# A change to a kernel

A Trainium2 kernel in raw Bass. Each change is traced through the code before it is run; then its result is given, and at the end why.

## The inputs

The reference program's inputs, by name, type and shape:

~~~text
L0_attn_x: float32 [4, 512, 512]
L0_attn_Wq: float32 [512, 2048]
L0_attn_Wk: float32 [512, 2048]
L0_attn_Wv: float32 [512, 2048]
L0_attn_Wa: float32 [512, 2048]
L0_attn_ba: float32 [2048]
L0_attn_Wb: float32 [512, 16]
L0_attn_bb: float32 [16]
L0_attn_Wg: float32 [512, 2048]
L0_attn_Wo: float32 [2048, 512]
L0_attn_cqw: float32 [2048, 1, 4]
L0_attn_cqb: float32 [2048]
L0_attn_ckw: float32 [2048, 1, 4]
L0_attn_ckb: float32 [2048]
L0_attn_cvw: float32 [2048, 1, 4]
L0_attn_cvb: float32 [2048]
L0_attn_ln_w: float32 [128]
L0_attn_ln_b: float32 [128]
L0_ffn_W_up: float32 [2048, 512]
L0_ffn_W_gate: float32 [2048, 512]
L0_ffn_W_down: float32 [512, 2048]
~~~

## The kernel

This version passes the check below. Parts that the changes do not touch are left out, as marked.

~~~python
import numpy as np
import concourse.bass as bass
from concourse import mybir
from contextlib import ExitStack
F32 = mybir.dt.float32
F32R = mybir.dt.float32r
ALU = mybir.AluOpType
ACT = mybir.ActivationFunctionType
AX = mybir.AxisListType
P = 128
B, S, HID = 4, 512, 512
NH, DV, KW = 16, 128, 4
E = 2048
HB = NH * B
CH = 32
NCH = S // CH
BL = 8
NBL = CH // BL
PAIRS = BL * (BL - 1) // 2
KT = HID // P
TOK = B * S
CT = B * CH
Z_MIN = -17.25
EPS = 1e-5
assert CT == P and DV == P
def fp32(ap):
    return ap.bitcast(F32)
class Mem:
    def __init__(self, nc, ctx, phase):
        self.nc, self.ctx, self.phase = nc, ctx, phase
    def sb(self, name, shape, dt=F32):
        return self.ctx.enter_context(self.nc.sbuf_tensor(f"{self.phase}_{name}", shape, dt))
    def ps(self, name):
        return self.ctx.enter_context(self.nc.psum_tensor(f"{self.phase}_{name}", [P, 512], F32))
    def sem(self, name):
        return self.ctx.enter_context(self.nc.semaphore(f"{self.phase}_{name}"))
def make_identity(nc, pool, ident, sem):
    nc.gpsimd.memset(ident[:, :], 0.0).then_inc(sem, 1)
    pool.wait_ge(sem, 1)
    nc.gpsimd.affine_select(out=ident[:, :], in_=ident[:, :], compare_op=ALU.not_equal, fill=1.0,
                            base=0, pattern=[[-1, P]], channel_multiplier=1).then_inc(sem, 1)
def projections(nc, x, w_mats, ba, wb, bb, conv_w, conv_b, scr):
    with ExitStack() as ctx:
        m = Mem(nc, ctx, "pa")
        ident = m.sb("ident", [P, P])
# ... lines 46 to 52 stand in the diff
        cv = [m.sb(f"cv{i}", [P, B, S]) for i in range(3)]
# ... lines 54 to 59 stand in the diff
        ba_sb = m.sb("ba_sb", [P, NH])
        bb_sb = m.sb("bb_sb", [NH, 1])
        beta = cv[0][0:NH, :, :]
        ps = [m.ps(f"ps{i}") for i in range(8)]
        s_const = m.sem("const")
        s_id = m.sem("id")
        s_x = [m.sem(f"x{i}") for i in range(4)]
        s_xt = m.sem("xt")
        s_xhi = m.sem("xhi")
        s_xlo = m.sem("xlo")
        s_wb = m.sem("wb")
        s_bp = m.sem("bp")
        s_beta = m.sem("beta")
        s_bst = m.sem("bst")
        s_bb = m.sem("bb")
        s_w = [m.sem(f"w{i}") for i in range(5)]
        s_whi = m.sem("whi")
        s_wlo = m.sem("wlo")
        s_mm = m.sem("mm")
        s_y = m.sem("y")
        s_zero = m.sem("zero")
        s_tap = m.sem("tap")
        s_silu = m.sem("silu")
        s_z = m.sem("z")
        s_exp = m.sem("exp")
        s_a = m.sem("a")
        s_ra = m.sem("ra")
        s_ng = m.sem("ng")
        s_g = m.sem("g")
        s_pr = m.sem("pr")
        s_vt = m.sem("vt")
        s_st = {n: m.sem(f"st_{n}") for n in ("q", "k", "ng", "vt", "A", "g", "r")}
        x_rows = x.rearrange("b (s p) d -> (b s) p d", p=P)
        NT = TOK // P
        w_dram = [w.rearrange("(k p) (h c) -> p h k c", p=P, c=P) for w in w_mats]
        st_dram = {n: scr[n].rearrange("n c h t -> c h n t") for n in outs}
        A, V, Q, K, G = range(5)
        YB = {V: 0, Q: 1, K: 0}
        CV = {V: 0, Q: 1, K: 2}
        PER_MAT = B
        TILES = 5 * PER_MAT
        bank = [ps[j % 5] for j in range(TILES)]
        N_PR = 21
# ... lines 103 to 114 stand in the diff
                    sp.dma_start(cbias[:, :, n], conv_b[n].rearrange("(h c) -> c h", c=P)).then_inc(s_const, 16)
# ... lines 116 to 124 stand in the diff
                             beta[:, b, :].rearrange("h (c t) -> h c t", t=CH)).then_inc(s_bst, 16)
            sp.wait_ge(s_bst, 16 * B)
            def weights(h):
                sp.wait_ge(s_wlo, 5 * h + 1)
                for mat in range(5):
                    sp.dma_start(w_in[:, mat, :, :], w_dram[mat][:, h, :, :]).then_inc(s_w[mat], 16)
            def head(h, first, left):
                if not first:
                    sp.wait_ge(s_st["ng"], 16 * h)
                sp.dma_start(outs["ng"][:, :, :, :].rearrange("p c b t -> p (c b t)"),
                             scr["beta"][h, :].partition_broadcast(P)).then_inc(s_bb, 16)
                def store(n):
                    sp.dma_start(st_dram[n][:, h, :, :], outs[n][:, :, :, :].rearrange("p n b t -> p n (b t)")).then_inc(s_st[n], 16)
                sp.wait_ge(s_ng, h + 1)
                store("ng")
                sp.wait_ge(s_pr, N_PR * (h + 1))
                store("A")
                for i in range(2):
                    sp.dma_start(scr["r"].rearrange("i n c h b k -> i c h n (b k)")[i, :, h, :, :],
                                 r_out[:, i, :, :, :].rearrange("p n b k -> p n (b k)")).then_inc(s_st["r"], 16)
                sp.wait_ge(s_vt, h + 1)
                store("vt")
                sp.wait_ge(s_silu, 3 * h + 2)
                store("q")
                if left >= 2:
                    weights(h + 2)
                sp.wait_ge(s_g, 4 * h + 8)
                store("g")
                sp.wait_ge(s_silu, 3 * h + 3)
                store("k")
            weights(1)
            head(0, True, NH - 1)
            with sp.Fori(1, NH - 2) as h:
                head(h, False, 2)
            head(NH - 2, False, 1)
            head(NH - 1, False, 0)
            for n in s_st:
                sp.wait_ge(s_st[n], (32 if n == "r" else 16) * NH)
# ... lines 163 to 169 stand in the diff
            at = lambda t, i: t[:, :, :].rearrange("p b (c n i) -> p i b c n", n=NBL, i=BL)[:, i]
            to = lambda t, i: t[:, :, :, :].rearrange("p c b (n i) -> p i b c n", i=BL)[:, i]
            tA, tI = outs["A"], outs["vt"]
            rv = r_out[:, :, :, :, :].rearrange("p i c b n -> p i b c n")
            mid = BL // 2
            nc.gpsimd.memset(to(tA, mid - 1), 1.0)
            def head(h, first):
                n = [0]
                def step(ins):
                    n[0] += 1
                    ins.then_inc(s_pr, 1)
                    return n[0]
                def mul(out, in0, in1, after=None):
                    if after:
                        pool.wait_ge(s_pr, N_PR * h + after)
                    return step(nc.gpsimd.tensor_tensor(out, in0, in1, ALU.mult))
                pool.wait_ge(s_a, h + 1)
                if not first:
                    pool.wait_ge(s_st["vt"], 16 * h)
                k = mul(to(tI, 2), at(av, 3), at(av, 2))
                k = mul(to(tI, 1), to(tI, 2), at(av, 1), k)
                k = mul(to(tI, 0), to(tI, 1), at(av, 0), k)
                step(nc.gpsimd.memset(to(tI, mid), 1.0))
                step(nc.gpsimd.tensor_copy(to(tI, mid - 1), at(av, mid - 1)))
                pool.wait_ge(s_ra, h + 1)
                k = mul(to(tI, 6), at(ra, 4), at(ra, 5))
                k = mul(to(tI, 7), to(tI, 6), at(ra, 6), k)
                step(nc.gpsimd.tensor_copy(to(tI, 5), at(ra, 4)))
                if not first:
                    pool.wait_ge(s_st["A"], 16 * h)
                k = mul(to(tA, 1), at(ra, 3), at(ra, 2))
                step(nc.gpsimd.tensor_copy(to(tA, 2), at(ra, 3)))
                k = mul(to(tA, 0), to(tA, 1), at(ra, 1), k)
                step(nc.gpsimd.tensor_copy(to(tA, 4), at(av, 4)))
                k = mul(to(tA, 5), at(av, 4), at(av, 5))
                k = mul(to(tA, 6), to(tA, 5), at(av, 6), k)
                k = mul(to(tA, 7), to(tA, 6), at(av, 7), k)
                if not first:
                    pool.wait_ge(s_st["r"], 32 * h)
                mul(rv[:, 0, :, :, 1:], to(tA, 7)[:, :, :, :-1], to(tI, 0)[:, :, :, 1:], k)
                k = mul(rv[:, 0, :, 1:, 0:1], to(tA, 7)[:, :, :-1, NBL - 1:], to(tI, 0)[:, :, 1:, 0:1])
                for j in range(1, NBL):
                    before = rv[:, 1, :, :, j - 1:j] if j > 1 else rv[:, 0, :, :, 0:1]
                    k = mul(rv[:, 1, :, :, j:j + 1], before, rv[:, 0, :, :, j:j + 1], k)
                step(nc.gpsimd.tensor_copy(rv[:, 1, :, :, 0:1], rv[:, 0, :, :, 0:1]))
                assert n[0] == N_PR
            head(0, True)
            with pool.Fori(1, NH) as h:
                head(h, False)
        @block.scalar
# ... lines 220 to 237 stand in the diff
                def split(mat):
                    if more:
                        act.wait_ge(s_w[mat], 16 * h + 32)
                        act.wait_ge(s_mm, TILES * h + PER_MAT * (mat + 1))
                        split_hi(mat)
                def rows(mat):
                    if mat == V and not first:
                        act.wait_ge(s_tap, 12 * h)
                    if mat == K:
                        act.wait_ge(s_tap, 12 * h + KW)
                    for b in range(B):
                        act.wait_ge(s_mm, TILES * h + PER_MAT * mat + b + 1)
                        nc.scalar.activation(y[YB[mat]][:, b, KW - 1:], bank[PER_MAT * mat + b][:, :], ACT.Copy).then_inc(s_y, 1)
                    split(mat)
                def silu(mat, n=None):
                    act.wait_ge(s_tap, 12 * h + KW * (CV[mat] + 1))
                    src = cv[CV[mat]]
                    if n:
                        if not first:
                            act.wait_ge(s_st[n], 16 * h)
                        out = outs[n][:, :, :, :].rearrange("p c b t -> p b c t")
                        nc.scalar.activation(out, src[:, :, :].rearrange("p b (c t) -> p b c t", t=CH), ACT.Silu).then_inc(s_silu, 1)
                    else:
                        nc.scalar.activation(src[:, :, :], src[:, :, :], ACT.Silu).then_inc(s_silu, 1)
                act.wait_ge(s_z, 4 * h + 4)
                if not first:
                    act.wait_ge(s_pr, N_PR * h)
                    act.wait_ge(s_ng, h)
                nc.scalar.activation(ra[:, :, :], av[:, :, :], ACT.Exp, scale=-1.0).then_inc(s_exp, 1)
                act.wait_ge(s_exp, h + 1)
                nc.scalar.activation(av[:, :, :], av[:, :, :], ACT.Sigmoid).then_inc(s_a, 1)
                split(A)
                rows(V)
                rows(Q)
                silu(V)
                rows(K)
                silu(Q, "q")
                if not first:
                    act.wait_ge(s_st["g"], 16 * h)
                for b in range(B):
                    act.wait_ge(s_mm, TILES * h + PER_MAT * G + b + 1)
                    nc.scalar.activation(outs["g"][:, :, b, :], bank[PER_MAT * G + b][:, :].rearrange("p (c t) -> p c t", t=CH), ACT.Sigmoid).then_inc(s_g, 1)
                split(G)
                silu(K, "k")
            head(0, True, True)
            with act.Fori(1, NH - 1) as h:
                head(h, False, True)
            head(NH - 1, False, False)
        @block.tensor
# ... lines 287 to 297 stand in the diff
                passes = [(w_hi, x_hi), (w_hi, x_lo), (w_lo, x_hi)]
                for k in range(KT):
                    for n, (w, xx) in enumerate(passes):
                        last = nc.tensor.matmul(out, w[:, mat, k, :], xx[:, k, b * S:(b + 1) * S],
                                                start=(k == 0 and n == 0), stop=(k == KT - 1 and n == 2))
# ... lines 303 to 309 stand in the diff
                    pe.wait_ge(s_wlo, 5 * h + mat + 2)
                    for b in range(B):
                        j = PER_MAT * mat + b
                        before = j - 5
                        if before < 0 and j == 0:
                            if not first:
                                pe.wait_ge(s_y, 12 * h)
                        elif before < 0:
                            pe.wait_ge(s_g, 4 * h + j)
                        elif before < PER_MAT:
                            pe.wait_ge(s_z, 4 * h + before + 1)
                        else:
                            pe.wait_ge(s_y, 12 * h + before - PER_MAT + 1)
                        product(bank[j][:, :], mat, b).then_inc(s_mm, 1)
            head(0, True)
            with pe.Fori(1, NH) as h:
                head(h, False)
        @block.vector
# ... lines 328 to 342 stand in the diff
            dve.wait_ge(s_bst, 16 * B)
            tile = lambda t, b: t[:, b, :].rearrange("p (c t) -> p c t", t=CH)
            def scaled_v(h):
                dve.wait_ge(s_silu, 3 * h + 1)
                dve.wait_ge(s_pr, N_PR * (h + 1))
                for b in range(B):
                    out = outs["vt"][:, :, b, :]
                    last = nc.vector.scalar_tensor_tensor(out=out, in0=tile(cv[CV[V]], b), scalar=float(DV) ** 0.5, in1=out,
                                                          op0=ALU.mult, op1=ALU.mult)
                last.then_inc(s_vt, 1)
            def head(h, first, more):
                def split(mat):
                    if more:
                        dve.wait_ge(s_whi, 5 * h + mat + 7)
                        split_lo(mat)
                def taps_of(mat):
                    n = CV[mat]
                    dve.wait_ge(s_y, 12 * h + 4 * n + 4)
                    if not first:
                        dve.wait_ge(s_silu, 3 * h)
                        dve.wait_ge(s_vt, h)
                    if mat == V:
                        dve.wait_ge(s_zero, 3)
                    yy, out = y[YB[mat]], cv[n][:, :, :]
                    tap = lambda k: taps[:, bass.ds(h, 1), n, k:k + 1].rearrange("p a k -> p (a k)")
                    bias = cbias[:, bass.ds(h, 1), n:n + 1].rearrange("p a k -> p (a k)")
                    nc.vector.tensor_scalar(out, yy[:, :, KW - 1:], tap(KW - 1), bias, ALU.mult, ALU.add).then_inc(s_tap, 1)
                    for k in range(KW - 1):
                        dve.wait_ge(s_tap, 12 * h + KW * n + k + 1)
                        nc.vector.scalar_tensor_tensor(out=out, in0=yy[:, :, k:k + S], scalar=tap(k), in1=out,
                                                       op0=ALU.mult, op1=ALU.add).then_inc(s_tap, 1)
                    split(mat)
                for b in range(B):
                    dve.wait_ge(s_mm, TILES * h + PER_MAT * A + b + 1)
                    nc.vector.tensor_scalar(av[:, b, :], bank[PER_MAT * A + b][:, :], ba_sb[:, bass.ds(h, 1)], Z_MIN,
                                            ALU.add, ALU.max).then_inc(s_z, 1)
                dve.wait_ge(s_exp, h + 1)
                nc.vector.tensor_scalar(ra[:, :, :], ra[:, :, :], 1.0, None, ALU.add).then_inc(s_ra, 1)
                dve.wait_ge(s_ra, h + 1)
                dve.wait_ge(s_bb, 16 * h + 16)
                for b in range(B):
                    out = outs["ng"][:, :, b, :]
                    last = nc.vector.scalar_tensor_tensor(out=out, in0=tile(ra, b), scalar=-1.0 / DV, in1=out,
                                                          op0=ALU.mult, op1=ALU.mult)
                last.then_inc(s_ng, 1)
                split(A)
                taps_of(V)
                taps_of(Q)
                scaled_v(h)
                taps_of(K)
                split(G)
            head(0, True, True)
            with dve.Fori(1, NH - 1) as h:
                head(h, False, True)
            head(NH - 1, False, False)
def weight_views(mats):
    return [mats[0].rearrange("(n p) d -> p n d", p=P), mats[1].rearrange("(n p) d -> p n d", p=P),
            mats[2].rearrange("(n p) (m d) -> p n m d", p=P, d=HID)]
def weight_piece(views, i, j):
    return views[i][:, 4 * j:4 * j + 4, :] if i < 2 else views[i][:, j, :, :]
def recurrence(nc, scr, mats, part):
    GR = HB // 4
    off = [sum(BL - 1 - i for i in range(j)) for j in range(BL)]
    HALF, QUART = HB // 2, HB // 4
    with ExitStack() as ctx:
        m = Mem(nc, ctx, "pb")
        kq = [m.sb(f"kq{i}", [P, 2, HB, CH]) for i in range(2)]
        ng = m.sb("ng", [P, HB, CH])
        rr = [m.sb(f"rr{i}", [P, 2, HB, NBL]) for i in range(2)]
        vt = m.sb("vt", [P, HB, CH])
        W = m.sb("W", [P, HB, CH])
        O = [m.sb(f"O{i}", [P, HB, CH]) for i in range(2)]
        X = m.sb("X", [P, HB, CH])
        XT = m.sb("XT", [P, GR, P])
        KTr = m.sb("KT", [P, GR, P])
        Gm = m.sb("Gm", [P, GR, 2, 4, CH])
        mask = m.sb("mask", [P, 2, 4, CH])
        crow = m.sb("crow", [P, HALF, P])
        UT = m.sb("UT", [P, HB, P])
        gst = m.sb("gst", [CH, 2, 512])
# ... lines 423 to 425 left out
        ident = m.sb("ident", [P, P])
        warm = m.sb("warm", [P, 512], mybir.dt.bfloat16)
        ps = [m.ps(f"ps{i}") for i in range(8)]
        psT, psD, wx = ps[0:2], ps[2:6], ps[6:8]
# ... lines 430 to 448 left out
        s_w = m.sem("w")
        s_x = [m.sem(f"x{i}") for i in range(2)]
# ... lines 451 to 487 left out
        def _(sp):
# ... lines 489 to 502 left out
            def compact(c):
# ... lines 504 to 506 left out
                with nc.allow_non_contiguous_dma(reason="compaction to the pairs, once per chunk"):
# ... lines 508 to 523 left out
            def cycle(c, p, kind):
                at, at_d = T_START + T_CH * c, D_START + D_CH * c
                if kind != FIRST:
                    sp.wait_ge(s_x[1], solved(c - 1, 3))
# ... lines 528 to 544 left out
                sp.wait_ge(s_w, 2 * c + 2)
                load(vt[:, :, :], "vt", c + 1, s_vl)
                sp.wait_ge(s_gc, 16 * (BL - 1) * (c + 2))
                sp.wait_ge(s_x[1], solved(c, 0))
# ... lines 549 to 554 left out
                sp.wait_ge(s_x[1], solved(c, 1))
# ... lines 556 to 566 left out
                sp.wait_ge(s_x[1], solved(c, 2))
# ... lines 568 to 604 left out
        def _(pool):
            tt = nc.gpsimd.tensor_tensor
            make_identity(nc, pool, ident, s_id)
# ... lines 608 to 610 left out
            for hf in range(2):
                nc.gpsimd.memset(X[:, HALF * hf:HALF * (hf + 1), :], 0.0).then_inc(s_x[hf], 2)
# ... lines 613 to 696 left out
        def _(act):
            def copy_t(at, j, out, by=1):
                act.wait_ge(s_tp, at + j + 1)
                nc.scalar.activation(out, psT[j % 2][:, :].rearrange("p (g k) -> p g k", g=4), ACT.Copy).then_inc(s_te, by)
# ... lines 701 to 706 left out
            def copy_gram(at, t, j, c, fresh=False, by=1):
# ... lines 708 to 710 left out
                nc.scalar.activation(gst[:, j % 2, :], psT[t % 2][0:CH, :], ACT.Copy).then_inc(s_te, by)
            def copy_key(at, t, w, hf, j, by=1):
# ... lines 713 to 715 left out
                for a, steps in enumerate(window(w)):
                    part = slice(16 - (steps.stop - steps.start), 16)
                    last = nc.scalar.activation(Gm[:, g:g + 4, a, :, steps], src[:, :, 1 - a, :, part], ACT.Copy)
                last.then_inc(s_te, by)
            def copy_x(at, past, c, n, hf, between=None):
                act.wait_ge(s_x[hf], solved(c, n))
                nc.scalar.activation(X[:, HALF * hf:HALF * (hf + 1), BL * n:BL * (n + 1)], x_of[hf], ACT.Copy).then_inc(s_xc[hf], 1)
# ... lines 723 to 727 left out
            def cycle(c, lower, upper, p, kind):
# ... lines 729 to 762 left out
                nc.scalar.activation(ngx[:, :, :], ng[:, HALF:HB, CH // 2:CH], ACT.Copy).then_inc(s_ngx, 1)
# ... lines 764 to 784 left out
            for j in range(4):
                act.wait_ge(s_tp, 4 + j + 1)
                nc.scalar.activation(decay_rows[:, 4 * j:4 * j + 4, :], psT[j % 2][0:HB, :].rearrange("p (c v) -> p c v", c=4), ACT.Copy).then_inc(s_te, 1)
# ... lines 788 to 795 left out
        def _(pe):
# ... lines 797 to 806 left out
            def transposes(at, j, srcs, by=1):
                bank = bank_t(at, j)
                for q, src in enumerate(srcs):
                    last = nc.tensor.transpose(bank[:, q * P:(q + 1) * P], src, ident[:, :])
# ... lines 811 to 942 left out
            for j in range(NCH // 4):
                bank = bank_t(0, 4 + j)
                for q in range(4):
                    decays = all_decays[:, 4 * j + q, :].rearrange("p (h n) -> p h n", n=NBL)[:, :, NBL - 1]
                    last = nc.tensor.transpose(bank[0:HB, q * P:(q + 1) * P], decays, ident[:, :])
# ... lines 948 to 956 left out
        def _(dve):
# ... lines 958 to 971 left out
            def first_v(at, c, hf):
                dve.wait_ge(s_vl, 16 * c + 16)
                dve.wait_ge(s_de, at + D_S[4 * hf + 3] + 1 + 4)
                tt(w_of[hf], w_of[hf], vt[:, HALF * hf:HALF * (hf + 1), 0:BL], ALU.subtract).then_inc(s_w, 1)
            def solve(c, n, hf, early=0):
                k = turn(c, n, hf) + early
                if n == 0:
                    dve.wait_ge(s_w, 2 * c + hf + 1)
# ... lines 980 to 991 left out
                for t in range(BL - 1):
# ... lines 993 to 998 left out
                    for q, qs, hs in quarters:
                        dve.wait_ge(s_sv, 27 * k + 1 + 4 * t + q + 1)
                        done = s_sv if w > 1 else s_x[hf]
# ... lines 1002 to 1066 left out
def attention_out(nc, x, wo, ln_w, ln_b, scr, res, stat):
    with ExitStack() as ctx:
# ... lines 1069 to 1075 left out
        x_in = [m.sb(f"x_in{i}", [P, HID]) for i in range(2)]
# ... lines 1077 to 1083 left out
        ident = m.sb("ident", [P, P])
# ... lines 1085 to 1095 left out
        ps = [m.ps(f"ps{i}") for i in range(8)]
# ... lines 1097 to 1105 left out
        s_x = [m.sem(f"x{i}") for i in range(2)]
# ... lines 1107 to 1132 left out
        def _(sp):
# ... lines 1134 to 1136 left out
            def load_x(c, p):
                for b in range(B):
                    sp.dma_start(x_in[p][b * CH:(b + 1) * CH, :], x.rearrange("b (c t) d -> c b t d", t=CH)[c, b, :, :]).then_inc(s_x[p], 16)
            load(o_in[0], "o", 0, s_o[0])
            load(a_in[0], "A", 0, s_a[0])
# ... lines 1142 to 1149 left out
            load(a_in[0], "A", 2, s_a[0])
# ... lines 1151 to 1155 left out
            load(a_in[1], "A", 1, s_a[1])
# ... lines 1157 to 1163 left out
            load(a_in[1], "A", 3, s_a[1])
            sp.wait_ge(s_oa, 3)
            load(a_in[0], "A", 4, s_a[0])
            def loads(k, p, left):
# ... lines 1168 to 1176 left out
                if left >= 5:
                    sp.wait_ge(s_oa, k + 4)
                    load(a_in[1 - p], "A", k + 5, s_a[1 - p])
# ... lines 1180 to 1185 left out
        def _(pool):
            make_identity(nc, pool, ident, s_id)
# ... lines 1188 to 1204 left out
        def _(act):
            act.wait_ge(s_c, 33)
            def squares(c):
                act.wait_ge(s_mu, 2 * c + 2)
                for h in range(NH):
                    last = nc.scalar.activation(nrm[:, h, :], ps[h // 4][:, (h % 4) * P:(h % 4 + 1) * P], ACT.Square, bias=nmu[:, h:h + 1],
# ... lines 1211 to 1214 left out
            def affine(c, p, first=False):
                if not first:
                    act.wait_ge(s_lo, c - 1)
                for j in range(4):
                    act.wait_ge(s_b, 4 * c + j + 1)
                    nc.scalar.activation(four(og[p], j), ps[4 + j % 2][:, :], ACT.Identity, bias=lnb[:, 0:1], scale=lnw[:, 0:1]).then_inc(s_ev, 1)
            def normal(c):
                act.wait_ge(s_shift, c + 1)
                for j in range(2):
                    for h in range(4 * j, 4 * j + 4):
                        last = nc.scalar.activation(nrm[:, h, :], ps[j][:, (h % 4) * P:(h % 4 + 1) * P], ACT.Identity, bias=shift[:, h:h + 1],
                                                    scale=rstd[:, h:h + 1])
                    last.then_inc(s_na, 1)
            def high(c, p):
                act.wait_ge(s_gm, 4 * c + 4)
                act.wait_ge(s_p, c + 1)
                nc.scalar.activation(og_hi[p][:, :, :], og[p][:, :, :], ACT.Copy).then_inc(s_hi, 1)
            squares(0)
            normal(0)
            for h in range(NH):
                if h % 4 == 0:
                    act.wait_ge(s_wl[h // 4], 16)
                nc.scalar.activation(wo_hi[:, h, :], wo_in[h // 4][:, h % 4, :], ACT.Copy).then_inc(s_wh, 1)
# ... lines 1238 to 1259 left out
        def _(pe):
            pe.wait_ge(s_id, 2)
            def to_tokens(c, p, first=False):
                pe.wait_ge(s_oa, c + 1)
                for j in range(4):
                    if not first:
                        pe.wait_ge(s_na if j < 2 else s_nv, 2 * (c - 1) + j % 2 + 1)
                    for q in range(4):
                        last = nc.tensor.transpose(ps[j][:, q * P:(q + 1) * P], o_in[p][:, 4 * j + q, :], ident[:, :])
                    last.then_inc(s_t, 1)
            def to_channels(c, first=False):
                for j in range(4):
# ... lines 1272 to 1274 left out
                    for q in range(4):
                        last = nc.tensor.transpose(ps[4 + j % 2][:, q * P:(q + 1) * P], nrm[:, 4 * j + q, :], ident[:, :])
                    last.then_inc(s_b, 1)
            def product(c, p):
                pe.wait_ge(s_lo, c + 1)
                pe.wait_ge(s_res, c + 1)
                passes = [(og_hi[p], wo_hi), (og_hi[p], wo_lo), (og_lo, wo_hi)]
                for h in range(NH):
                    for n, (o, w) in enumerate(passes):
                        last = nc.tensor.matmul(ps[6 + p][:, :], o[:, h, :], w[:, h, :], start=(h == 0 and n == 0), stop=(h == NH - 1 and n == 2))
                last.then_inc(s_p, 1)
# ... lines 1286 to 1289 left out
            with pe.Fori(0, NCH // 2 - 1) as i:
                for p in range(2):
                    to_tokens(i * 2 + p + 2, p)
                    to_channels(i * 2 + p + 1)
                    product(i * 2 + p, p)
            to_channels(NCH - 1)
            product(NCH - 2, 0)
            product(NCH - 1, 1)
        @block.vector
        def _(dve):
            dve.wait_ge(s_c, 33)
            def means(c):
                for j in range(4):
                    dve.wait_ge(s_t, 4 * c + j + 1)
                    nc.vector.tensor_reduce(sums[:, 4 * j:4 * j + 4], ps[j][:, :].rearrange("p (h v) -> p h v", h=4), AX.X, ALU.add).then_inc(s_sum, 1)
# ... lines 1305 to 1307 left out
            def normal(c, first=False):
# ... lines 1309 to 1312 left out
                for j in range(2, 4):
                    for h in range(4 * j, 4 * j + 4):
                        last = nc.vector.tensor_scalar(nrm[:, h, :], ps[j][:, (h % 4) * P:(h % 4 + 1) * P], mu[:, h:h + 1], rstd[:, h:h + 1],
# ... lines 1316 to 1326 left out
            def residual(c, i, p):
                dve.wait_ge(s_p, c + 1 + 2)
                dve.wait_ge(s_x[p], 64 * i + 64)
                dve.wait_ge(s_st, c + 1)
                nc.vector.tensor_tensor(rs[:, :], ps[6 + p][:, :], x_in[p][:, :], ALU.add).then_inc(s_r, 1)
                dve.wait_ge(s_r, c + 1 + 2)
                nc.vector.bn_stats(bn[:, :], rs[:, :]).then_inc(s_bn, 1)
                nc.vector.tensor_tensor(res[:, bass.ds(c, 1), :], ps[6 + p][:, :].unsqueeze(1), x_in[p][:, :].unsqueeze(1), ALU.add).then_inc(s_res, 1)
# ... lines 1335 to 1369 left out
def ternary(nc, mats, tern, scales, part):
# ... lines 1371 to 1373 left out
    with ExitStack() as ctx:
        m = Mem(nc, ctx, "pd")
        w = [m.sb(f"w{i}", [P, NP, HID]) for i in range(2)]
        ident = m.sb("ident", [P, P])
# ... lines 1378 to 1381 left out
        ps = [m.ps(f"ps{i}") for i in range(8)]
        s_id = m.sem("id")
        s_w = [[m.sem(f"w{i}_{j}") for j in range(4)] for i in range(2)]
# ... lines 1385 to 1391 left out
        def _(sp):
            for i in range(3):
                for j in range(4):
                    if i == 2:
                        sp.wait_ge(s_tr, 4 * j + 4)
                    sp.dma_start(w[i % 2][:, 4 * j:4 * j + 4, :], weight_piece(views, i, j)).then_inc(s_w[i % 2][j], 16)
        @block.gpsimd
        def _(pool):
            make_identity(nc, pool, ident, s_id)
# ... lines 1401 to 1403 left out
        def _(act):
            act.wait_ge(s_id, 4)
            for i in range(3):
                for n in range(NP):
                    act.wait_ge(s_tr, NP * i + n + 1)
                    nc.scalar.activation(dest(tern, i, n), ps[2 + n % 4][:, :].rearrange("p (k e) -> p k e", k=4), ACT.Identity,
                                         bias=back[:, 0:1]).then_inc(s_ev, 1)
        @block.tensor
        def _(pe):
            pe.wait_ge(s_id, 3)
            pe.wait_ge(s_scale, 1)
            nc.tensor.matmul(ps[0][:, 0:3], ones[:, :], tot[:, :], start=True, stop=True).then_inc(s_scale, 1)
            for i in range(3):
                for n in range(NP):
# ... lines 1418 to 1421 left out
                    for k in range(4):
                        last = nc.tensor.transpose(ps[2 + n % 4][:, k * P:(k + 1) * P], w[i % 2][:, n, k * P:(k + 1) * P], ident[:, :])
                    last.then_inc(s_tr, 1)
        @block.vector
        def _(dve):
            nc.vector.tensor_reduce(tot[:, :], part[:, :, :], AX.X, ALU.add).then_inc(s_scale, 1)
            dve.wait_ge(s_scale, 2)
            nc.vector.tensor_scalar(scales[:, :], ps[0][:, 0:3], 1.0 / COUNT, 1e-8, ALU.mult, ALU.add).then_inc(s_scale, 1)
# ... lines 1430 to 1432 left out
            for i in range(3):
                for j in range(4):
                    ww = w[i % 2][:, 4 * j:4 * j + 4, :].rearrange("p n d -> p (n d)")
                    dve.wait_ge(s_w[i % 2][j], 16 * (i // 2 + 1))
# ... lines 1437 to 1444 left out
def feed_forward(nc, tern, scales, res, stat, out):
    EB = E // 512
    with ExitStack() as ctx:
        m = Mem(nc, ctx, "pe")
        ident = m.sb("ident", [P, P])
# ... lines 1450 to 1453 left out
        xT_hi = [m.sb(f"xT_hi{i}", [P, KT, P], F32R) for i in range(2)]
        xT_lo = [m.sb(f"xT_lo{i}", [P, KT, P], F32R) for i in range(2)]
# ... lines 1456 to 1464 left out
        ps = [m.ps(f"ps{i}") for i in range(8)]
# ... lines 1466 to 1470 left out
        s_xt = m.sem("xt")
# ... lines 1472 to 1500 left out
        def _(pool):
            make_identity(nc, pool, ident, s_id)
# ... lines 1503 to 1505 left out
        def split_hi(act, out, bank):
            return nc.scalar.activation(out[:, :, :], bank[:, :].rearrange("p (k t) -> p k t", k=4), ACT.Copy)
        @block.scalar
        def _(act):
            act.wait_ge(s_c, 1)
            nc.scalar.activation(std[:, :], stat[:, :, 1], ACT.Sqrt, bias=eps[:, 0:1]).then_inc(s_sd, 1)
            def x_hi(c, p):
                act.wait_ge(s_xt, c + 1)
                split_hi(act, xT_hi[p], ps[7]).then_inc(s_xh, 1)
            def silu(c, e):
                act.wait_ge(s_ug, EB * c + e + 1)
                nc.scalar.activation(sil[e % 2][:, :], ps[2 * (e % 2)][:, :], ACT.Silu, scale=scales[:, 0:1]).then_inc(s_si, 1)
            def h_hi(c, e):
                act.wait_ge(s_ht, EB * c + e + 1)
                split_hi(act, hT_hi[e % 2], ps[4 + e % 2]).then_inc(s_hh, 1)
# ... lines 1521 to 1523 left out
            def chunk(c, p, more, first=False):
# ... lines 1525 to 1533 left out
                if more:
                    x_hi(c + 1, 1 - p)
                h_hi(c, 3)
            x_hi(0, 0)
# ... lines 1538 to 1544 left out
        def _(pe):
            pe.wait_ge(s_id, 2)
            def x_tp(c, p, first=False):
# ... lines 1548 to 1550 left out
                for k in range(KT):
                    last = nc.tensor.transpose(ps[7][:, k * P:(k + 1) * P], x1s[p][:, k * P:(k + 1) * P], ident[:, :])
                last.then_inc(s_xt, 1)
            def up_gate(c, p, e):
                pe.wait_ge(s_xl, c + 1)
                pe.wait_ge(s_h, EB * c + e + (2 - 1))
                for n in range(2):
                    for k in range(KT):
                        for q, xx in enumerate((xT_hi[p], xT_lo[p])):
                            last = nc.tensor.matmul(ps[2 * (e % 2) + n][:, :], xx[:, k, :], tern[n][:, k, e * 512:(e + 1) * 512],
                                                    start=(k == 0 and q == 0), stop=(k == KT - 1 and q == 1))
                last.then_inc(s_ug, 1)
            def h_t(c, e):
                pe.wait_ge(s_h, EB * c + e + 1 + 2)
                pe.wait_ge(s_hl, EB * c + e + 1)
                for k in range(4):
                    last = nc.tensor.transpose(ps[4 + e % 2][:, k * P:(k + 1) * P], hid[e % 2][:, k * P:(k + 1) * P], ident[:, :])
                last.then_inc(s_ht, 1)
            def down(c, e, first=False):
# ... lines 1570 to 1572 left out
                for k in range(4):
                    for q, hh in enumerate((hT_hi[e % 2], hT_lo[e % 2])):
                        last = nc.tensor.matmul(ps[6][:, :], hh[:, k, :], tern[2][:, 4 * e + k, :],
# ... lines 1576 to 1601 left out
        def _(dve):
# ... lines 1603 to 1611 left out
            def x_lo(c, p):
                dve.wait_ge(s_xh, c + 1)
                nc.vector.tensor_tensor(xT_lo[p][:, :, :], ps[7][:, :].rearrange("p (k t) -> p k t", k=4), fp32(xT_hi[p][:, :, :]), ALU.subtract).then_inc(s_xl, 1)
            def hidden(c, e):
                dve.wait_ge(s_si, EB * c + e + 1)
                nc.vector.scalar_tensor_tensor(out=hid[e % 2][:, :], in0=ps[2 * (e % 2) + 1][:, :], scalar=scales[:, 1:2], in1=sil[e % 2][:, :],
                                               op0=ALU.mult, op1=ALU.mult).then_inc(s_h, 1)
            def h_lo(c, e):
                dve.wait_ge(s_hh, EB * c + e + 1)
                nc.vector.tensor_tensor(hT_lo[e % 2][:, :, :], ps[4 + e % 2][:, :].rearrange("p (k t) -> p k t", k=4), fp32(hT_hi[e % 2][:, :, :]), ALU.subtract).then_inc(s_hl, 1)
            def output(c, i, p):
# ... lines 1623 to 1625 left out
                nc.vector.scalar_tensor_tensor(out=ys[p][:, :], in0=ps[6][:, :], scalar=scales[:, 2:3], in1=x1s[p][:, :],
# ... lines 1627 to 1633 left out
            def chunk(c, i, p, more, first=False):
# ... lines 1635 to 1650 left out
                if more:
                    x_lo(c + 1, 1 - p)
# ... lines 1653 to 1661 left out
            x_lo(0, 0)
# ... lines 1663 to 1670 left out
def layer(nc, x, Wq, Wk, Wv, Wa, ba, Wb, bb, Wg, Wo, cqw, cqb, ckw, ckb, cvw, cvb, ln_w, ln_b, W_up, W_gate, W_down, out):
    scr = {n: nc.dram_tensor(f"scratch_{n}", (NCH, P, NH, CT), F32, kind="Internal").ap() for n in ("q", "k", "ng", "vt", "A", "g", "o")}
# ... lines 1673 to 1678 left out
    with ExitStack() as ctx:
# ... lines 1680 to 1685 left out
        tern = [m.sb("t_up", [P, KT, E], F32R), m.sb("t_gate", [P, KT, E], F32R), m.sb("t_down", [P, E // P, HID], F32R)]
# ... lines 1687 to 1707 left out
~~~

## The check

Each version is built for the chip and then run in the instruction-level simulator with its race detector on. The run must end, and the outputs must be finite and agree with the reference within bounds. A version can fail by a data race, a semaphore race, a deadlock, NaN or inf, wrong values, a read of memory that it has not written, or a refusal by the build. The simulator fills memory that was never written with NaN and refuses most reads of bytes that still belong to an earlier tile.

## Change 1, to the kernel above

~~~diff
--- before.py
+++ after.py
@@ -46,7 +46,6 @@
         x_hi = m.sb("x_hi", [P, KT, TOK], F32R)
         x_lo = m.sb("x_lo", [P, KT, TOK], F32R)
         w_in = m.sb("w_in", [P, 5, KT, P])
-        x_in = w_in[:, 1:5, :, :]
         w_hi = m.sb("w_hi", [P, 5, KT, P], F32R)
         w_lo = m.sb("w_lo", [P, 5, KT, P], F32R)
         y = [m.sb(f"y{i}", [P, B, KW - 1 + S]) for i in range(2)]
@@ -54,6 +53,7 @@
         av = m.sb("av", [P, B, S])
         ra = m.sb("ra", [P, B, S])
         outs = {n: m.sb(f"o_{n}", [P, NCH, B, CH]) for n in ("q", "k", "ng", "vt", "A", "g")}
+        x_in = [outs[n][:, :, :, :].rearrange("p n b t -> p (n b t)").rearrange("p (i k d) -> p i k d", i=4, k=KT) for n in ("q", "k", "A", "g")]
         r_out = m.sb("r_out", [P, 2, NCH, B, NBL])
         taps = m.sb("taps", [P, NH, 3, KW])
         cbias = m.sb("cbias", [P, NH, 3])
@@ -103,12 +103,12 @@
         block = ctx.enter_context(nc.Block())
         @block.sync
         def _(sp):
-            for i in range(NT):
-                if i >= 4:
-                    sp.wait_ge(s_xt, i - 3)
-                sp.dma_start(x_in[:, i % 4, :, :], x_rows[i, :, :].rearrange("p (k d) -> p k d", k=KT)).then_inc(s_x[i % 4], 16)
+            for j in range(4):
+                sp.dma_start(x_in[j].rearrange("p i k d -> p i (k d)"), x_rows[4 * j:4 * j + 4, :, :].rearrange("i p d -> p i d")).then_inc(s_x[j], 16)
             sp.wait_ge(s_zero, 1)
-            sp.dma_start(w_in[:, 0, :, 0:NH], wb.rearrange("(k p) h -> p k h", p=P)).then_inc(s_wb, 16)
+            sp.dma_start(w_in[:, G, :, 0:NH], wb.rearrange("(k p) h -> p k h", p=P)).then_inc(s_wb, 16)
+            for mat in range(G):
+                sp.dma_start(w_in[:, mat, :, :], w_dram[mat][:, 0, :, :]).then_inc(s_w[mat], 16)
             with nc.allow_non_contiguous_dma(reason="small constants, channels on the partitions"):
                 for n in range(3):
                     sp.dma_start(taps[:, :, n, :], conv_w[n].rearrange("(h c) o k -> c h (o k)", c=P)).then_inc(s_const, 16)
@@ -116,9 +116,7 @@
                 sp.dma_start(ba_sb[:, :], ba.rearrange("(h c) -> c h", c=P)).then_inc(s_const, 16)
                 sp.dma_start(bb_sb[:, :], bb.rearrange("(h o) -> h o", o=1)).then_inc(s_const, 16)
             sp.wait_ge(s_wlo, 1)
-            sp.wait_ge(s_xt, NT)
-            for mat in range(5):
-                sp.dma_start(w_in[:, mat, :, :], w_dram[mat][:, 0, :, :]).then_inc(s_w[mat], 16)
+            sp.dma_start(w_in[:, G, :, :], w_dram[G][:, 0, :, :]).then_inc(s_w[G], 16)
             sp.wait_ge(s_beta, B)
             for b in range(B):
                 sp.dma_start(scr["beta"].rearrange("h (c b t) -> h b c t", b=B, t=CH)[:, b, :, :],
@@ -163,7 +161,7 @@
         @block.gpsimd
         def _(pool):
             make_identity(nc, pool, ident, s_id)
-            nc.gpsimd.memset(w_in[:, 0, :, :], 0.0).then_inc(s_zero, 1)
+            nc.gpsimd.memset(w_in[:, G, :, :], 0.0).then_inc(s_zero, 1)
             for i in range(2):
                 nc.gpsimd.memset(y[i][:, :, 0:KW - 1], 0.0).then_inc(s_zero, 1)
             nc.gpsimd.memset(r_out[:, :, :, :, :], 0.0).then_inc(s_g, 4)
@@ -220,18 +218,18 @@
         def _(act):
             for i in range(NT):
                 act.wait_ge(s_xt, i + 1)
-                nc.scalar.activation(x_hi[:, :, i * P:(i + 1) * P], ps[i % 4][:, :].rearrange("p (k t) -> p k t", k=KT), ACT.Copy).then_inc(s_xhi, 1)
+                nc.scalar.activation(x_hi[:, :, i * P:(i + 1) * P], ps[i % 8][:, :].rearrange("p (k t) -> p k t", k=KT), ACT.Copy).then_inc(s_xhi, 1)
             def split_hi(mat):
                 nc.scalar.activation(w_hi[:, mat, :, :], w_in[:, mat, :, :], ACT.Copy).then_inc(s_whi, 1)
             act.wait_ge(s_wb, 16)
-            split_hi(0)
+            split_hi(G)
             act.wait_ge(s_const, 128)
             for b in range(B):
                 act.wait_ge(s_bp, b + 1)
                 nc.scalar.activation(beta[:, b, :], ps[b][0:NH, :], ACT.Sigmoid, bias=bb_sb[:, 0:1]).then_inc(s_beta, 1)
             for mat in range(5):
                 act.wait_ge(s_w[mat], 16)
-                if mat == 0:
+                if mat == G:
                     act.wait_ge(s_bp, B)
                 split_hi(mat)
             def head(h, first, more):
@@ -287,11 +285,11 @@
         def _(pe):
             pe.wait_ge(s_id, 2)
             for i in range(NT):
-                pe.wait_ge(s_x[i % 4], 16 * (i // 4 + 1))
-                if i >= 4:
-                    pe.wait_ge(s_xlo, i - 3)
+                pe.wait_ge(s_x[i // 4], 16)
+                if i >= 8:
+                    pe.wait_ge(s_xlo, i - 7)
                 for k in range(KT):
-                    last = nc.tensor.transpose(ps[i % 4][:, k * P:(k + 1) * P], x_in[:, i % 4, k, :], ident[:, :])
+                    last = nc.tensor.transpose(ps[i % 8][:, k * P:(k + 1) * P], x_in[i // 4][:, i % 4, k, :], ident[:, :])
                 last.then_inc(s_xt, 1)
             pe.wait_ge(s_xlo, NT)
             def product(out, mat, b):
@@ -303,7 +301,7 @@
                 return last
             pe.wait_ge(s_wlo, 1)
             for b in range(B):
-                product(ps[b][:, :], 0, b).then_inc(s_bp, 1)
+                product(ps[b][:, :], G, b).then_inc(s_bp, 1)
             pe.wait_ge(s_beta, B)
             def head(h, first):
                 for mat in range(5):
@@ -328,15 +326,15 @@
         def _(dve):
             for i in range(NT):
                 dve.wait_ge(s_xhi, i + 1)
-                nc.vector.tensor_tensor(x_lo[:, :, i * P:(i + 1) * P], ps[i % 4][:, :].rearrange("p (k t) -> p k t", k=KT),
+                nc.vector.tensor_tensor(x_lo[:, :, i * P:(i + 1) * P], ps[i % 8][:, :].rearrange("p (k t) -> p k t", k=KT),
                                         fp32(x_hi[:, :, i * P:(i + 1) * P]), ALU.subtract).then_inc(s_xlo, 1)
             def split_lo(mat):
                 nc.vector.tensor_tensor(w_lo[:, mat, :, :], w_in[:, mat, :, :], fp32(w_hi[:, mat, :, :]), ALU.subtract).then_inc(s_wlo, 1)
             dve.wait_ge(s_whi, 1)
-            split_lo(0)
+            split_lo(G)
             for mat in range(5):
                 dve.wait_ge(s_whi, 2 + mat)
-                if mat == 0:
+                if mat == G:
                     dve.wait_ge(s_bp, B)
                 split_lo(mat)
             dve.wait_ge(s_const, 128)
~~~

### Trace

1. Hunks in order, by what each touches.
   - Hunk 1 drops `x_in = w_in[:, 1:5, :, :]`.
   - Hunk 2 makes `x_in` a list of four views [P, 4, KT, 128] over `outs["q"]`, `outs["k"]`, `outs["A"]` and `outs["g"]`.
   - Hunk 3 replaces sixteen x loads with four, one per `s_x[j]`, and drops the `s_xt, i - 3` waits. `wb` now goes to `w_in[:, G, :, 0:NH]`, and mats 0 to 3 load right after it.
   - Hunk 4 drops `sp.wait_ge(s_xt, NT)`; only `w_in[:, G]` loads after `s_wlo >= 1`.
   - Hunk 5 makes Pool zero `w_in[:, G]`.
   - Hunk 6 (ACT) evacuates from `ps[i % 8]`, uses `split_hi(G)` for wb, and keys the `s_bp` wait on G.
   - Hunk 7 (PE) waits `s_x[i // 4] >= 16`, and `s_xlo >= i - 7` from i = 8, over eight banks.
   - Hunk 8 has the beta product use mat G.
   - Hunk 9 mirrors this on DVE.

2. Shapes. `outs[n]` is [128, 16, 4, 32], so 2048 elements per partition, equal to 4 * 4 * 128. The DMA destination becomes [128, 4, 512]. The source `x_rows[4j:4j+4]` is [4, 128, 512], permuted to [128, 4, 512]. They match, and the last dim is contiguous on both sides. Partitions come from dim 0 of the SBUF view. No tensor is added, so space does not grow. The names resolve: `outs` is defined one line earlier, and `G` is bound before any block body uses it.

3. Transposes over eight banks. Trips i = 0 to 7 fill `ps[0..7]` with no reuse. Trip i = 8 writes `ps[0]` and waits `s_xlo >= 1`. That is DVE's read of tile 0, which itself followed `s_xhi >= 1`, ACT's read. Trip i = 15 writes `ps[7]` after `s_xlo >= 8`, so tile 7 has been read by both engines. For the input, i = 0..3 need `s_x[0] = 16` and i = 12..15 need `s_x[3] = 16`. Each semaphore carries one DMA here, so 16 means landed. After the loop `s_xlo >= NT` guards the beta product's use of `ps[0..3]`. All of this is ordered.

4. The wb slot. Is `w_in[:, G]` ordered? Pool's memset gives `s_zero` 1, SP waits for it, and wb lands with `s_wb = 16`. ACT waits for that and makes `w_hi[:, G]` (`s_whi` 1). DVE waits 1 and makes `w_lo[:, G]` (`s_wlo` 1). SP overwrites `w_in[:, G]` only after `s_wlo >= 1`, so both readers are finished. PE's beta product waits `s_wlo >= 1` and reads mat G of both splits. No gap here.

5. First-head weights. Mats 0 to 3 load into parts of `w_in` that x no longer occupies, and nothing else wrote them. ACT's loop gives `s_whi` 2 to 6, DVE's gives `s_wlo` 2 to 6. `w_hi[:, G]` is rewritten only after `s_bp >= B`, as is `w_lo[:, G]`, so the beta products have finished reading. `weights(1)` waits `s_wlo >= 6`, the count of all five splits plus the first. PE in `head(0)` waits `5 * h + mat + 2`, which is 2 for mat 0 and 6 for G. The counts agree. For a cycle: the G load needs only `s_wlo` 1, which needs only wb, so there is no deadlock.

6. The new home of x: who else touches `outs["q"]`, `outs["k"]` and `outs["g"]` early? The first writes are ACT's `silu(Q, "q")`, `silu(K, "k")` and the G sigmoid. Each waits on `s_tap` or `s_mm` of head 0. Those follow PE's `head(0)`, which comes after all sixteen transposes in PE order and after `pe.wait_ge(s_xlo, NT)`, itself reached only once every transpose result was consumed. These three tiles are safe. `outs["ng"]` and `outs["vt"]` hold no x.

7. `outs["A"]`, which is `x_in[2]`. Pool's writes inside `head` come after `pool.wait_ge(s_a, h + 1)`, so they are late enough. Is there a write outside `head`? Yes: `nc.gpsimd.memset(to(tA, mid - 1), 1.0)`, with `tA = outs["A"]` and mid = 4. This stands in Pool's preamble before `head(0, True)`.

8. Which waits precede that memset? Pool's stream is `make_identity` (a wait on its own `s_id`), the memset of `w_in[:, G]`, two of `y`, one of `r_out`, and then this memset. None waits on `s_x`, `s_xt` or anything from SP or PE. Every line of this stretch is visible. The memset also carries no increment, and SP's four x DMAs are issued first on its queue with no wait.

9. Do the bytes overlap? `to(t, 3)` selects t = 8n + 3 of the 32 positions, for all 16 chunks and 4 batches: 16 * 4 * 4 = 256 elements per partition, on all 128 partitions. In flat offsets these are 3, 11, 19, ... up to 2043. DMA j = 2 writes all 2048 elements of the same partitions. PE's transposes i = 8..11 read them all. So Pool's memset conflicts with a DMA write and with PE reads, and no semaphore lies between either pair. The Trainium skill's overview says engines run in parallel and synchronise only through semaphores; issue from another queue gives no order.

10. Could some later edge order it? The memset precedes Pool's first `s_pr` step in program order, but PE's transposes are finished long before any `s_pr` matters. SP's x load of j = 2 waits on nothing. So neither direction, memset before load or load before memset, is enforced.

11. Was this harmless before? The old x staging was in `w_in[:, 1:5]`, and Pool's memset there covered only index 0. The memset of `tA` had no competitor. The move creates the conflict.

12. Value consequences. `head` writes tA positions 0, 1, 2, 4, 5, 6 and 7; position 3 is never rewritten and relies on the single preamble memset. If the DMA lands after the memset, the ones are replaced by x and every stored "A" has wrong numbers at position 3 of each block. If the memset lands after the DMA but before the transposes, x has 1.0 in those columns for rows of i = 8..11. Only a memset after the transposes would leave both right. The values are finite in either case, so no NaN arises from this.

13. Other remainders. `r_out`, `y`, `cv[0]` as beta and `av` are untouched by the staging. The store of "A" waits on `s_pr`. Nothing more appears in the printed lines.

14. Weighing. The one fault is the unordered Pool memset of `outs["A"]` against the x load and the transposes of group 2. The lack of an edge is certain on every schedule, and it arises in the first microseconds of the phase. Wrong values would be the later symptom, met only when outputs are compared. The race detector should therefore report the overlap on `outs["A"]` first. Forecast: failure by data race.

Verdict before the run: it fails with a data race (chance of passing: 3 in 100).

### Result

The version failed with a data race.

~~~text
RaceCondition: Single-core race (core 0)
WRITE(pa_o_A) without proper synchronization with prior op WRITE(pa_o_A) which is Pool instruction #12, but this WRITE is only synchronized with Pool instructions through #4. The current op is SDMA packets on HWDGE queue of SP (qSPDynamicHW) engines 0,1,2,3,4,5,6,7,8,9,10,11,12,13,14,15 (#2 on engine 0).
Prior Instruction I-224 :  PL Memset out=[dt.float32@pa_o_A_set+3:[[2048, 128], [32, 4], [128, 16], [8, 4]]] mode=Const constant=1065353216 
Current Instruction I-54 :  SP DMACopy out=[dt.float32@pa_o_A_set:[[2048, 128], [512, 4], [1, 512]]] in=[dt.float32@in_x_set+524288:[[512, 128], [65536, 4], [1, 512]]] queue=qSPDynamicHW mode=Copy oob_is_err=True cce_op=AluOpType.bypass single_packet=False ant_dge_precooked=True  update:S[pa_x2]+=16
~~~

## Trying a fix

Steps 7 to 10 found it. The message's prior op, Pool #12 (I-224, `pa_o_A_set+3`), is that memset. I-54, updating `pa_x2`, is the load into `x_in[2]`. Pool needs `s_xt >= 12`: transposes 8 to 11 read this tile after `s_x[2]` reached 16.

~~~diff
--- before.py
+++ after.py
@@ -171,4 +171,5 @@
             rv = r_out[:, :, :, :, :].rearrange("p i c b n -> p i b c n")
             mid = BL // 2
+            pool.wait_ge(s_xt, 12)
             nc.gpsimd.memset(to(tA, mid - 1), 1.0)
             def head(h, first):
~~~

The wait orders the memset after the four transposes of `x_in[2]` and, through PE's wait on `s_x[2]`, after its load. The ones then survive until the stores of "A". No cycle arises: those transposes need only `s_id`, x and `s_xlo`, and Pool's `s_id`, `s_zero` and `s_g` increments all precede the wait. Later `s_xt` increments follow the counted ones on PE. The other three staging tiles are first written after head 0 products. A hidden second fault is the remaining risk. Chance of passing: 93 in 100.

The patched version passed the check.

The pass confirms that an order behind the transposes of i = 8..11, and through `s_x[2]` behind the load, ends the race with no deadlock; the patched version was not run on a chip. The patch cures the fault. It gives up only the overlap of this one memset with the loads and transposes: Pool's next work, in `head`, already waits for `s_a`, which follows them. No other place needs mending.

## Why change 1 failed

The deciding rule is the one in the Trainium skill's overview: engines run in parallel and synchronise only through semaphores, so the place of a memset in Pool's preamble by itself, with no semaphore between, orders it against nothing on SP or PE. Before the change x was staged in `w_in[:, 1:5]`, and the memset of `tA` had no competitor. A chip could be harmed: lost ones in A, or 1.0 inside x (not run).

The trace in hindsight. Steps 7 to 10 decided it, and they hold: a preamble memset outside `head`, with no wait on SP or PE before it, on bytes that the j = 2 copy writes. One clause of step 5 is false: `s_wlo` 1 does not need only wb, because ACT and DVE reach `split_hi(G)` and `split_lo(G)` only after their loops over all sixteen x tiles. Those loops need the transposes, whose x loads SP issues first, so the finding of no deadlock stands. The failing run shows the missing edge between memset and load. The conflict with the transposes of i = 8..11 stayed unreported but follows from the same lines, and the wait in the patched version removes both. The pass is consistent with steps 3 to 6, which found bank reuse, the `w_in[:, G]` slot and the other staged tiles ordered. Step 14's "in the first microseconds" is a guess that no printed line supports. The value effects in step 12 were not observed in a run.

To carry over. When staging data moves into a buffer that has another use, list every access to that buffer, above all one-time initialising memsets in another engine's preamble. For each pair of an old and a new access of which at least one writes the same bytes, find the wait or the explicit drain, or the chain of them, that orders the two.
